# A change to a kernel

A Trainium2 kernel in raw Bass. Each change is traced through the code before it is run; then its result is given, and at the end why.

## The inputs

The reference program's inputs, by name, type and shape:

~~~text
x: float32 [2, 512, 128]
cond_1024: float32 [2, 128]
mask_Bx1x1xS_ff0: float32 [2, 1, 1, 512]
L0_cond_w_q: float32 [128, 128]
L0_cond_b_q: float32 [128]
L0_cond_w_k: float32 [128, 128]
L0_cond_b_k: float32 [128]
L0_cond_w_v: float32 [128, 128]
L0_cond_b_v: float32 [128]
L0_cond_w_o: float32 [128, 128]
L0_cond_b_o: float32 [128]
L0_cond_w_f1: float32 [128, 512]
L0_cond_b_f1: float32 [512]
L0_cond_w_f2: float32 [512, 128]
L0_cond_b_f2: float32 [128]
L0_cond_w_ada: float32 [128, 768]
L0_cond_b_ada: float32 [768]
L0_attn_qkv_w: float32 [192, 128]
L0_attn_qkv_alpha: float32 [192, 1]
L0_attn_bias_q: float32 [1, 16, 1, 1]
L0_attn_bias_k: float32 [1, 16, 1, 1]
L0_attn_q_alpha: float32 [1, 16, 1, 1]
L0_attn_q_zp: float32 [1, 16, 1, 1]
L0_attn_k_alpha: float32 [1, 16, 1, 1]
L0_attn_k_zp: float32 [1, 16, 1, 1]
L0_attn_v_alpha: float32 [1, 16, 1, 1]
L0_attn_v_zp: float32 [1, 16, 1, 1]
L0_attn_attn_alpha: float32 [1, 16, 1, 1]
L0_attn_attn_zp: float32 [1, 16, 1, 1]
L0_attn_proj_w: float32 [128, 64]
L0_attn_proj_b: float32 [128]
L0_attn_proj_alpha: float32 [128, 1]
L0_cond2_c_attn_w: float32 [128, 384]
L0_cond2_c_attn_b: float32 [384]
L0_cond2_c_proj_w: float32 [128, 128]
L0_cond2_c_proj_b: float32 [128]
L0_cond2_uk_w: float32 [128, 128]
L0_cond2_uk_b: float32 [128]
L0_cond2_uv_w: float32 [128, 128]
L0_cond2_uv_b: float32 [128]
L0_ffn_wqkv: float32 [2, 128, 1536]
L0_ffn_q_scale: float32 [2, 64]
L0_ffn_k_scale: float32 [2, 64]
L0_ffn_wo: float32 [2, 512, 128]
L0_ffn_ln_g: float32 [2, 128]
L0_ffn_ln_b: float32 [2, 128]
L0_ffn_w1: float32 [2, 128, 682]
L0_ffn_b1: float32 [2, 682]
L0_ffn_w2: float32 [2, 341, 128]
L0_ffn_b2: float32 [2, 128]
~~~

## The kernel

This version passes the check below. Parts that the changes do not touch are left out, as marked.

~~~python
from contextlib import ExitStack
import numpy as np
import concourse.bass as bass
from concourse import mybir
F32 = mybir.dt.float32
F16 = mybir.dt.float16
BF16 = mybir.dt.bfloat16
U8 = mybir.dt.uint8
U16 = mybir.dt.uint16
ALU = mybir.AluOpType
ACT = mybir.ActivationFunctionType
X = mybir.AxisListType.X
P = 128
B, S, D = 2, 512, 128
TB = S // P
T = B * TB
H = 16
HD = D // H
# ... lines 19 to 24 left out
DH, DHD, WINDOW, DEPTH = 8, 64, 64, 2
INNER = DH * DHD
HID = int(D * 4 * 2 / 3)
# ... lines 28 to 49 left out
def build(nc, d, out):
    with ExitStack() as ctx:
# ... lines 52 to 57 left out
        sem = Semaphores()
        count = {}
        def signal(ins, name, n=1):
# ... lines 61 to 63 left out
        ps = ctx.enter_context(nc.psum_tensor("ps", [P, 8, 512], F32))
# ... lines 65 to 69 left out
        next_row = cst[:, 2 * P + 256:3 * P + 256]
        next_tile = cst[:, 3 * P + 256:4 * P + 256]
        ident = cst[:, 0:P]
# ... lines 73 to 77 left out
        rope = sb("rope", [P, 4, TB, DHD])
# ... lines 79 to 84 left out
        staged = sb("staged", [P, 2, 1024], F16)
        o_tok = sb("o_tok", [P, T, D])
        small = {}
        def sm(name, n=T):
            if name not in small:
                small[name] = sb("s_" + name, [P, n])
            return small[name][:, :]
# ... lines 92 to 144 left out
        qkvD = carve([T, 3 * INNER], start=0)
        qTD = carve([INNER // P, T * P])
        kTD = carve([INNER // P, T * P])
        oTD = carve([INNER // P, T * P])
        sqD = oTD.rearrange("p a b -> p (a b)").rearrange("p (n c) -> p n c", n=TB)
        probTD = carve([2, 512])
        gateT = carve([2, 512], start=0)
        hidTD = carve([3, T * P], start=8192)
# ... lines 153 to 156 left out
        w_h1 = sb("w_h1", [P, DEPTH, 2 * HID])
        w_h2 = sb("w_h2", [P, DEPTH, 3, D])
        ropeL = sb("ropeL", [P, 4, TB, DHD])
        TURN = {n: i for i, n in enumerate(("a", "ao", "m", "b", "bo", "c", "co", "d0", "e0", "d1", "e1"))}
# ... lines 161 to 171 left out
        def twice_a(engine, b, copy):
            for i, (pad, pairs) in enumerate(((padq, ((0, 1), (2, 3))), (padk, ((0, 2), (1, 3))))):
                a = pad[:, TB * b:TB * b + TB, :].rearrange("p t (h s e) -> p t h s e", s=4, e=HD)
                for (src, dst), name in zip(pairs, ("highA", "lowA")):
                    engine.wait_ge(sem[name], 2 * b + i + 1)
                    copy(a[:, :, :, dst, :], a[:, :, :, src, :]).then_inc(sem[f"twiceA{b}"], 1)
        def keys_and_values_b(engine, b, copy):
            r = slice(TB * b, TB * b + TB)
# ... lines 180 to 182 left out
            for i in range(2):
                copy(pads[:, :, :, i, :], k).then_inc(sem[f"kvB{b}"], 1)
            copy(vB[:, r, :, 0:HQ], v).then_inc(sem[f"kvB{b}"], 1)
# ... lines 186 to 191 left out
        def again_c(engine, b, copy):
            for k, (pad, slots) in enumerate(((padqC, Q_SLOTS), (padkC, K_SLOTS))):
                a = pad[:, TB * b:TB * b + TB, :].rearrange("p t (h s) -> p t h s", h=H)
                for i in range(2):
                    engine.wait_ge(sem["partC"], 6 * b + 3 * k + i + 1)
                    first = slots[i][0]
                    for c in slots[i][1:]:
                        copy(a[:, :, :, c:c + HD], a[:, :, :, first:first + HD]).then_inc(sem[f"againC{b}"], 1)
        def place(tile):
            return {3: (0, 0), 2: (1, 0), 0: (1, 384), 1: (2, 0)}[tile]
        def at(tile):
# ... lines 203 to 213 stand in the diff
            return ps[:, 6 * (u % 2):6 * (u % 2) + 2, 0:256].rearrange("p j (a k) -> p j a k", k=P)
        def rope_terms(engine, t0, n, i, t1, t2, step):
            q = qkvD[:, t0:t0 + n, 512 * i:512 * i + 512].rearrange("p t (h c) -> p t h c", h=DH)
            def tab(k, a, w):
                return ropeL[:, k, t0 % TB:t0 % TB + n, a:a + w].unsqueeze(2).to_broadcast([P, n, DH, w])
            step(engine.tensor_tensor(t1, q, tab(2 * i, 0, 64), ALU.mult))
            step(engine.tensor_tensor(t2[:, :, :, 0:32], q[:, :, :, 32:64], tab(2 * i + 1, 0, 32), ALU.mult))
            step(engine.tensor_tensor(t2[:, :, :, 32:64], q[:, :, :, 0:32], tab(2 * i + 1, 32, 32), ALU.mult))
            return engine.tensor_tensor(q if i == 0 else t1, t1, t2, ALU.add)
        def scale_k(engine, t0, n, t1):
# ... lines 224 to 229 stand in the diff
            return a.unsqueeze(2).to_broadcast([P, a.shape[1], k])
        block = ctx.enter_context(nc.Block())
        @block.sync
        def _(sp):
# ... lines 234 to 252 left out
            load(rope[:, :, :, :], d["rope"].rearrange("k (t p) c -> p k t c", p=P), "w2_in")
            load(b1T[:, :, :], d["b1T"], "w3_in")
            for l in range(DEPTH):
                load(w_d1[:, l, :], d["wqkv"][l], "w3_in")
                load(w_do[:, l, :, :], d["wo"][l].rearrange("(c p) n -> p c n", p=P), "w3_in")
                load(w_h1[:, l, :], d["w1"][l], "w3_in")
                load(w_h2[:, l, 0:2, :], d["w2"][l, 0:2 * P].rearrange("(c p) n -> p c n", p=P), "w3_in")
                load(w_h2[0:HID - 2 * P, l, 2, :], d["w2"][l, 2 * P:HID], "w3_in")
# ... lines 261 to 265 left out
        def _(pool):
            def step(ins, name="pool_step"):
                pool.wait_ge(sem[name], signal(ins, name))
# ... lines 269 to 275 left out
            for b in range(B):
                pool.wait_ge(sem["hfA"], b + 1)
                r = slice(TB * b, TB * b + TB)
                nc.gpsimd.tensor_tensor(vA[:, r, :, 0:HD], z[:, r, 2 * D:3 * D].rearrange("p t (h e) -> p t h e", e=HD),
                                        sm("one", T * H).rearrange("p (t h) -> p t h", h=H)[:, r, :].unsqueeze(3)
                                        .to_broadcast([P, TB, H, HD]), ALU.mult).then_inc(sem["vA"], 1)
# ... lines 282 to 317 left out
            mask = maskT[:, :].unsqueeze(2).unsqueeze(3).to_broadcast([P, T, H, 1])
# ... lines 319 to 324 left out
            for b in range(B):
                pool.wait_ge(sem["qC"], b + 1)
                r = slice(TB * b, TB * b + TB)
                nc.gpsimd.tensor_tensor(zsq[:, r, D:2 * D], z[:, r, 0:D], per_tile(img[:, b, 0:D], TB), ALU.mult)\
                    .then_inc(sem["zimg"], 1)
                nc.gpsimd.tensor_copy(vC[:, r, :, 0:HD], z[:, r, 2 * D:3 * D].rearrange("p t (h e) -> p t h e", e=HD))\
# ... lines 331 to 338 stand in the diff
                if t % TB:
# ... lines 340 to 348 stand in the diff
                        if u % 2 == 0:
                            mixed_values(l, TB * b + u // 2)
                        pool.wait_ge(sem["ratesD"], U + 1)
                        rs = sm("rsD", 16)[:, 4 * (U % 4):4 * (U % 4) + 4]
                        nc.gpsimd.tensor_tensor(prob_d(U), prob_d(U), per_row(rs, P), ALU.mult).then_inc(sem["normD"], 1)
        @block.scalar
        def _(act):
# ... lines 356 to 360 left out
            def squares(src, t, out, name):
                nc.scalar.activation(wide["sq"][:, t, :], src[:, t, :], ACT.Square, accum_out=sm(out)[:, t:t + 1])\
# ... lines 363 to 392 left out
            def copy_half(p, half, rows=P):
                act.wait_ge(sem["turned"], 2 * TURN[p] + half + 1)
                nc.scalar.activation(uT[0:rows, half * 512:half * 512 + 512], ps[0:rows, 6 + half, :], ACT.Copy)\
                    .then_inc(sem["turned_copied"], 1)
            def copy_shifted(l, half):
                c = half * 512
                act.wait_ge(sem["turned"], 2 * TURN[f"d{l}"] + half + 1)
                nc.scalar.activation(uT[0:64, c:c + 512], ps[0:64, 6 + half, :], ACT.Copy)
                nc.scalar.activation(uT[64:P, c + 1:c + 512], ps[64:P, 6 + half, 0:511], ACT.Copy)\
                    .then_inc(sem["turned_copied"], 1)
# ... lines 403 to 438 left out
            for n in range(B * 4 * TB):
                for half in range(2):
# ... lines 441 to 443 left out
                    nc.scalar.activation(prob[:, n % 2, half * 1024:half * 1024 + 1024],
                                         ps[:, 2 * half:2 * half + 2, :], ACT.Exp,
                                         scale=HD ** -0.5).then_inc(sem["expA"], 1)
# ... lines 447 to 450 left out
            for half in range(2):
                for t in range(TB * half, TB * half + TB):
# ... lines 453 to 455 left out
                    nc.scalar.activation(wide["sq"][:, 4 * (t % 2):4 * (t % 2) + 4, :].rearrange("p a b -> p (a b)"),
                                         hid1[:, t, :], ACT.Square, accum_out=sm("f2")[:, t:t + 1]).then_inc(sem["f2"], 1)
                for g in range(4 * half, 4 * half + 4):
                    act.wait_ge(sem["h1_T"], g + 1)
                    nc.scalar.activation(hid1T[:, g % 4, (g // 4) * 512:(g // 4) * 512 + 512],
                                         ps[:, 6 + g % 2, :], ACT.Copy).then_inc(sem["h1_uT"], 1)
# ... lines 462 to 466 left out
            def codes_half(m):
# ... lines 468 to 470 left out
                copy_codes(lambda o, a: nc.scalar.activation(o, a, ACT.Copy), m, 0).then_inc(sem["ptcB0"], 1)
            for n in range(B * H):
                for j in range(4):
# ... lines 474 to 478 left out
                    nc.scalar.activation(prob[:, n % 2, j * 512:j * 512 + 512], ps[:, j, :], ACT.Exp,
                                         bias=sm("nmB", 8)[:, c:c + 1],
                                         accum_out=sm("sumB", 8)[:, c:c + 1]).then_inc(sem["expB"], 1)
# ... lines 482 to 489 left out
            for n in range(B * H + 1):
                b, h = divmod(n, H)
                if n < B * H:
                    for i, qt in enumerate((3, 2, 0, 1)):
# ... lines 494 to 499 left out
                        nc.scalar.activation(probC[:, n % 2, at(qt):at(qt) + w], ps[:, bank, col:col + w], ACT.Exp,
                                             bias=nmx[:, TB * b + qt, h:h + 1]).then_inc(sem["expC"], 1)
                if n >= 1:
# ... lines 503 to 510 left out
                    nc.scalar.activation(prob_t(m), ps[:, 3:5, :].rearrange("p a b -> p (a b)"), ACT.Copy).then_inc(sem["ptC_A"], 1)
                if n >= 1 and n % H == 0:
                    b = n // H - 1
                    act.wait_ge(sem["imx"], b + 1)
                    nc.scalar.activation(eimg[:, TB * b:TB * b + TB, :], simg[:, TB * b:TB * b + TB, :], ACT.Exp)\
# ... lines 516 to 518 left out
            for l in range(DEPTH):
                def squares_d(b):
                    r = slice(TB * b, TB * b + TB)
                    act.wait_ge(sem["devD"], B * l + b + 1)
                    nc.scalar.activation(sqL[:, r, :], devL[:, r, :], ACT.Square).then_inc(sem["lnsq"], 1)
                def roots_d(b):
# ... lines 525 to 534 stand in the diff
                    act.wait_ge(sem["d_mm"], T * l + t + 1)
                    k = 3 * (t % 2)
                    nc.scalar.activation(qkvD[:, t, :], ps[:, k:k + 3, :].rearrange("p a b -> p (a b)"), ACT.Copy)\
                        .then_inc(sem["d_ev"], 1)
                    if t >= TB:
                        act.wait_ge(sem["d_ss"], T * l + t - 3)
                    act.wait_ge(sem["d_ev"], T * l + t + 1)
# ... lines 542 to 583 stand in the diff
                gates(0, 0)
                gates(0, 1)
                squares_d(1)
# ... lines 587 to 592 left out
        def _(dve):
            V = nc.vector
            def step(ins, name="dve_step"):
                dve.wait_ge(sem[name], signal(ins, name))
            def free(ins, name="dve_step"):
                signal(ins, name)
# ... lines 599 to 602 left out
            def mul(o, a, b, name="dve_step"):
                step(V.tensor_tensor(o, a, b, ALU.mult), name)
            def add(o, a, b, name="dve_step"):
                step(V.tensor_tensor(o, a, b, ALU.add), name)
            def ts(o, a, s1, op1, s2=None, op2=None, name="dve_step"):
# ... lines 608 to 611 left out
            def stt(o, a, s1, b, op1, op2, name="dve_step"):
                step(V.scalar_tensor_tensor(out=o, in0=a, scalar=s1, in1=b, op0=op1, op1=op2), name)
            def total(o, a, name="dve_step"):
# ... lines 615 to 648 left out
            def modulate(p, sc, sh):
# ... lines 650 to 653 left out
                for b in range(B):
# ... lines 655 to 657 left out
                    dve.wait_ge(sem["dve_step"], count["dve_step"])
# ... lines 659 to 701 left out
            def put_o(l, t):
                dve.wait_ge(sem["pvD"], T * 2 * l + 2 * t + 2)
                free(V.tensor_copy(oTD[:, :, t * P:t * P + P], ps[:, 4 + t % 2, :].rearrange("p (a b) -> p a b", b=P)),
                     "o_D")
# ... lines 706 to 825 left out
            def scale_b(b):
                if b == 0:
                    dve.wait_ge(sem["dve_step"], count["dve_step"])
# ... lines 829 to 874 left out
            for n in range(B * H + 5):
                if n < B * H:
                    for half in range(2):
# ... lines 878 to 881 left out
                        free(V.tensor_reduce(sm("nmB", 8)[:, c:c + 2], ps[:, 2 * half:2 * half + 2, :], X, ALU.max,
                                             negate=True), "maxB")
# ... lines 884 to 956 left out
            for n in range(B * H + 4):
# ... lines 958 to 979 left out
                if 1 <= n <= B * H:
# ... lines 981 to 986 left out
                    free(V.tensor_copy(prob_v(m), ps[:, 5, 0:256]), "ptC_V")
                if n in (H + 2, B * H + 2):
                    b = n // H - 1
                    r = slice(TB * b, TB * b + TB)
                    dve.wait_ge(sem["eimg"], b + 1)
                    mul(o_tok[:, r, :].rearrange("p t (h e) -> p t h e", e=HD),
                        img[:, b, D:2 * D].rearrange("p (h e) -> p h e", e=HD).unsqueeze(1).to_broadcast([P, TB, H, HD]),
                        eimg[:, r, :].unsqueeze(3).to_broadcast([P, TB, H, HD]))
                g = (n - 6) // 4
                if n >= 6 and (n - 6) % 4 == 0:
                    dve.wait_ge(sem["pvC"], g + 1)
                    free(V.tensor_copy(oT[:, g % 2, :], ps[:, 6, :]), "oT_C")
                if n >= 7 and (n - 7) % 4 == 0:
# ... lines 1000 to 1003 left out
                    if g % 4 == 3:
# ... lines 1005 to 1008 left out
                        ob = o_tok[:, TB * b:TB * b + TB, :].rearrange("p t (h e) -> p t h e", e=HD)
                        add(ob, ob, outC[:, :, :, 0:HD])
                        mul(ob, ob, outC[:, :, :, HD].unsqueeze(3).to_broadcast([P, TB, H, HD]), "ocn")
            f, h = wide["u"], wide["x1"]
            def send(b):
                step(V.tensor_copy(h[:, TB * b:TB * b + TB, 0:64], f[:, TB * b:TB * b + TB, 0:64]), "f_mid")
# ... lines 1015 to 1021 stand in the diff
            dn, dq8 = sm("dn", 16 * T), sm("dq8", 8 * T)
            for l in range(DEPTH):
                step(V.memset(uT[64:P, 0:T * P:512], 0.0), "constants")
                for i, name in ((0, "q_scale"), (2, "k_scale")):
                    s_ = v_(name)[:, l * DHD:(l + 1) * DHD]
                    mul(ropeL[:, i], rope[:, i], per_tile(s_, TB))
                    for a in range(2):
                        mul(ropeL[:, i + 1, :, 32 * a:32 * a + 32], rope[:, i + 1, :, 32 * a:32 * a + 32],
                            per_tile(s_[:, 32 - 32 * a:64 - 32 * a], TB),
                            name="dve_step")
                def norms(t):
                    dve.wait_ge(sem["d_sq"], T * l + t + 1)
                    free(V.tensor_reduce(sm("dss", 16 * T)[:, 16 * t:16 * t + 16],
                                         sqD[:, t % TB, :].rearrange("p (n c) -> p n c", c=DHD), X, ALU.add), "d_ss")
                def factors(b):
                    dve.wait_ge(sem["d_n"], B * l + b + 1)
                    d_ = dn[:, 64 * b:64 * b + 64]
                    ts(d_, d_, 1e-12, ALU.max)
# ... lines 1040 to 1061 stand in the diff
                    ts(sm("s1")[:, r], sm("s1")[:, r], 1.0 / D, ALU.mult)
                    step(V.tensor_tensor(devL[:, r, :], h[:, r, :], per_row(sm("s1")[:, r]), ALU.subtract), "devD")
                def variance(b):
                    r = slice(TB * b, TB * b + TB)
                    dve.wait_ge(sem["lnsq"], B * l + b + 1)
                    total(sm("var")[:, r], sqL[:, r, :])
                    ts(sm("var")[:, r], sm("var")[:, r], 1.0 / D, ALU.mult, 1e-5, ALU.add, "lnvar")
                def normalise(b):
                    r = slice(TB * b, TB * b + TB)
                    dev = devL[:, r, :]
                    dve.wait_ge(sem["lnstd"], B * l + b + 1)
                    recip(sm("std")[:, r], sm("std")[:, r])
                    for t in range(TB * b, TB * b + TB):
                        free(V.scalar_tensor_tensor(out=devL[:, t, :], in0=devL[:, t, :], scalar=sm("std")[:, t:t + 1],
# ... lines 1076 to 1143 stand in the diff
                    r = slice(TB * b, TB * b + TB)
                    dve.wait_ge(sem["g_mm"], B * l + b + 1)
                    step(V.tensor_tensor(f[:, r, :], f[:, r, :], ps[:, 5 - b, :].rearrange("p (t c) -> p t c", t=TB),
                                         ALU.add), "g_ev")
                    add(f[:, r, :], f[:, r, :], per_tile(v_("b2")[:, l * D:(l + 1) * D], TB), "f_ready")
# ... lines 1149 to 1155 stand in the diff
                gated(0, 1)
                variance(1)
# ... lines 1158 to 1164 left out
        def _(pe):
            M = nc.tensor.matmul
            def transposes(p, src, rows=P, tiles=range(T)):
                for t in tiles:
                    ins = nc.tensor.transpose(ps[0:rows, 6 + t // 4, (t % 4) * P:(t % 4) * P + P], src(t), ident)
                    if t % 4 == 3:
                        ins.then_inc(sem["turned"], 1)
            def project(p, lhs, rhs, n, chunks=1):
                for t in range(T):
                    if t % 4 == 0 and p != "f":
                        pe.wait_ge(sem["turned_copied"], 2 * TURN[p] + t // 4 + 1)
                    if t >= 6:
                        pe.wait_ge(sem["taken"], projected(p, t - 6))
                    for c in range(chunks):
                        ins = M(ps[:, t % 6, 0:n], lhs(t, c), rhs(c), start=(c == 0), stop=(c == chunks - 1))
                    ins.then_inc(sem["projected"], 1)
            def keep_busy(n):
                for _ in range(n):
                    M(ps[:, 5, :], ones16[:, :], ones16[:, 0:1].to_broadcast([P, 512]), start=True, stop=True)
# ... lines 1184 to 1359 left out
            for b in range(B):
                M(ps[:, 2 + b, 0:2 * D], cond_b[:, b, :], w_img[:, :], start=True, stop=True).then_inc(sem["imgP"], 1)
# ... lines 1362 to 1424 left out
            for n in range(B * H + 4):
# ... lines 1426 to 1435 left out
                if n + 1 < B * H:
                    s_c(n + 1, slice(0, 1))
# ... lines 1438 to 1446 left out
            transposes("co", lambda t: o_tok[:, t, :])
# ... lines 1448 to 1450 left out
            for l in range(DEPTH):
                for t in range(T):
# ... lines 1453 to 1461 left out
                    if t % TB == 0:
                        pe.wait_ge(sem["turned_copied"], 2 * TURN[f"d{l}"] + t // TB + 1)
                        if l == 0:
                            pe.wait_ge(sem["taken"], projected("co", T - 1))
                    if t >= 2:
                        pe.wait_ge(sem["d_ev"], T * l + t - 1)
# ... lines 1468 to 1502 stand in the diff
                          start=True, stop=False)
                    for a in range(2):
                        for half in range(2):
                            for j in range(2):
                                r, pair = slice(64 * j, 64 * j + 64), 2 * (u % 2) + a
                                q = qTD[r, pair, t * P + WINDOW * half:t * P + WINDOW * half + WINDOW]
                                o = scores_d(u)[WINDOW * half:WINDOW * half + WINDOW, j, a, :]
                                k = kTD[r, pair, t * P:t * P + P]
                                if half == 0:
                                    if t % TB:
                                        M(o[:, WINDOW:P], q, kTD[r, pair, t * P - WINDOW:t * P], start=False, stop=False)
                                    o, k = o[:, 0:WINDOW], k[:, 0:WINDOW]
                                ins = M(o, q, k, start=False, stop=(a == 1))
                    ins.then_inc(sem["sD"], 1)
                def pv_d(t, v):
                    for half in range(2):
                        rows = slice(0, WINDOW if half == 0 and t % TB == 0 else P)
                        for a in range(2):
                            for j in range(2):
                                pair, c = 2 * (v % 2) + a, P * (2 * j + a) + WINDOW * half
                                values = 2 * INNER * half + DHD * (2 * pair + j)
                                o = P * pair + WINDOW * half
# ... lines 1525 to 1565 stand in the diff
                def hidden(b, c):
# ... lines 1567 to 1576 stand in the diff
                    pe.wait_ge(sem["hg"], 3 * (B * l + b + 1))
                    for tt in range(TB):
                        for c in range(3):
                            w = CHUNK[c]
                            ins = M(ps[:, 5 - b, tt * P:tt * P + P], hidTD[0:w, c, 512 * b + tt * P:512 * b + tt * P + P],
# ... lines 1582 to 1585 left out
                shift_rows(1)
# ... lines 1587 to 1593 left out
def rope_tables():
# ... lines 1595 to 1601 left out
    scale = (base[None, :] ** power[:, None]).astype(f)
# ... lines 1603 to 1605 left out
    return np.stack([both(cos * scale, cos * scale), both(-sin * scale, sin * scale),
# ... lines 1607 to 1650 left out
~~~

## The check

Each version is built for the chip and then run in the instruction-level simulator with its race detector on. The run must end, and the outputs must be finite and agree with the reference within bounds. A version can fail by a data race, a semaphore race, a deadlock, NaN or inf, wrong values, a read of memory that it has not written, or a refusal by the build. The simulator fills memory that was never written with NaN and refuses most reads of bytes that still belong to an earlier tile. The race detector takes semaphore waits and drains, with what follows from them, as order. Queue order serves between TensorE's matmuls and transposes, except in the row-tile case below; on another engine it does not order a compute instruction's write after an earlier compute instruction's read, whatever the distance. It also counts as data races, when nothing orders them, two engines on one PSUM bank and 32-partition quadrant, reads included; two matmuls from different row tiles of one tiling mode into one bank and quadrant; and two Pool instructions in which different Q7 cores both read or both write the same 16 partitions, the cores being counted from each operand's start partition. A wait on an engine's compute instruction covers its earlier compute instructions. Most reads of SBUF or PSUM bytes last written under another tensor's name are refused, padding included.

## Change 1, to the kernel above

~~~diff
--- before.py
+++ after.py
@@ -203,11 +203,16 @@
             bank, col = place(tile)
             return 512 * bank + col
         nmx, simg, eimg = (sm(n, T * H).rearrange("p (t h) -> p t h", h=H) for n in ("nmx", "simg", "eimg"))
-        S_BANKS = (0, 1, 6, 7)
         devL = o_tok[:, :, :]
         sqL = staged[:, :, :].bitcast(F32).rearrange("p a (b c) -> p (a b) c", c=D)
-        def evacuate_qk(copy, b, i):
-            return copy((qTD, kTD)[i // 4][:, i % 4, b * 512:b * 512 + 512], ps[:, S_BANKS[i % 4], :])
+        UNITS = 2 * T
+        PIECES = 4
+        def turned_piece(p, i):
+            return (kTD, qTD)[i // 2][:, 2 * (i % 2):2 * (i % 2) + 2, 2 * P * p:2 * P * p + 2 * P]
+        def shifted_d(b):
+            return ps[:, 7, 0:256] if b else ps[:, 1, 256:512]
+        def spare_d(s):
+            return ps[:, 6 * s:6 * s + 2, 256:512]
         def prob_d(U):
             return (wide["sq"], wide["dev"])[U // 2 % 2][:, 4 * (U % 2):4 * (U % 2) + 4, :]
         def scores_d(u):
@@ -224,6 +229,10 @@
             k = qkvD[:, t0:t0 + n, 512:1024].rearrange("p t (h c) -> p t h c", h=DH)
             factor = sm("dn", 16 * T)[:, 16 * t0:16 * t0 + 16 * n].rearrange("p (t k h) -> p t k h", t=n, k=2)[:, :, 1, :]
             return engine.tensor_tensor(k, t1, factor.unsqueeze(3).to_broadcast([P, n, DH, DHD]), ALU.mult)
+        def rotated_k(p):
+            if p == 0:
+                return kTD[:, 0, :].rearrange("p (t h c) -> p t h c", t=2, h=DH)
+            return kTD[:, 2:4, 512:1024].rearrange("p t (h c) -> p t h c", h=DH)
         def per_tile(a, n=T):
             return a.unsqueeze(1).to_broadcast([P, n, a.shape[1]])
         def per_row(a, k=D):
@@ -331,8 +340,7 @@
                     .then_inc(sem["vC"], 1)
             again_c(pool, 1, nc.gpsimd.tensor_copy)
             def mixed_values(l, t):
-                b = t // TB
-                pool.wait_ge(sem["qkT_D"], 8 * (B * l + b) + 4)
+                pool.wait_ge(sem["qkT_D"], PIECES * (T // 2 * l + t // 2 + 1))
                 if T * l + t:
                     pool.wait_ge(sem["normD"], 2 * (T * l + t))
                 step(nc.gpsimd.tensor_copy(qkvD[0:WINDOW, t, 0:INNER], qkvD[0:WINDOW, t, 2 * INNER:3 * INNER]), "mixD")
@@ -340,9 +348,9 @@
                     step(nc.gpsimd.tensor_copy(qkvD[WINDOW:P, t, 0:INNER], qkvD[WINDOW:P, t - 1, 2 * INNER:3 * INNER]), "mixD")
             for l in range(DEPTH):
                 pool.wait_ge(sem["d_dn"], B * l + 1)
-                for t in (0, 2):
-                    r1 = qTD[:, t // 2, :].rearrange("p (t h c) -> p t h c", t=2, h=DH)
-                    scale_k(nc.gpsimd, t, 2, r1).then_inc(sem["rope0"], 1)
+                for p in range(2):
+                    pool.wait_ge(sem["ropeK"], 2 * l + p + 1)
+                    scale_k(nc.gpsimd, 2 * p, 2, rotated_k(p)).then_inc(sem["keys0"], 1)
                 for b in range(B):
                     for u in range(TB * 2):
                         U = T * 2 * l + TB * 2 * b + u
@@ -525,10 +533,10 @@
                     r = slice(TB * b, TB * b + TB)
                     act.wait_ge(sem["lnvar"], B * l + b + 1)
                     nc.scalar.activation(sm("std")[:, r], sm("var")[:, r], ACT.Sqrt).then_inc(sem["lnstd"], 1)
-                def turned_qk(b):
-                    for i in range(8):
-                        act.wait_ge(sem["qkT_D"], 8 * (B * l + b) + i + 1)
-                        evacuate_qk(lambda o, a: nc.scalar.activation(o, a, ACT.Copy), b, i).then_inc(sem["qk_ev"], 1)
+                def turned_qk(p, i, s):
+                    n = PIECES * (T // 2 * l + p) + (i if p else (i + 2) % 4)
+                    act.wait_ge(sem["qkT_D"], n + 1)
+                    nc.scalar.activation(turned_piece(p, i), spare_d(s), ACT.Copy).then_inc(sem["qk_ev"], 1)
                 for t in range(T):
                     if t in (0, 2):
                         copy_shifted(l, t // 2)
@@ -542,42 +550,42 @@
                     nc.scalar.activation(sqD[:, t % TB, :], qkvD[:, t, 0:2 * INNER], ACT.Square).then_inc(sem["d_sq"], 1)
                     if t in (TB, T - 1):
                         if t == T - 1:
-                            turned_qk(0)
+                            for k, i in enumerate((2, 3, 0, 1)):
+                                turned_qk(0, i, 1 - k % 2)
                         b = t // (T - 1)
                         act.wait_ge(sem["d_ss"], T * l + TB * (b + 1))
                         nc.scalar.activation(sm("dn", 16 * T)[:, 64 * b:64 * b + 64], sm("dss", 16 * T)[:, 64 * b:64 * b + 64],
                                              ACT.Sqrt).then_inc(sem["d_n"], 1)
-                for b in range(B):
-                    for u in range(TB * 2 + 2):
-                        U = T * 2 * l + TB * 2 * b + u
-                        if u == TB * 2 and b == 0:
-                            turned_qk(1)
-                        if u < TB * 2:
-                            act.wait_ge(sem["maxD"], U + 1)
-                            if U >= 4:
-                                act.wait_ge(sem["ptD"], U - 3)
-                            for k in range(4):
-                                j, a = divmod(k, 2)
-                                c = 4 * (U % 4) + k
-                                h = 8 * (TB * b + u // 2) + 4 * (u % 2) + 2 * a + j
-                                nc.scalar.activation(prob_d(U)[:, k, :], scores_d(u)[:, j, a, :], ACT.Exp,
-                                                     scale=sm("dq8", 8 * T)[:, h:h + 1], bias=sm("nbD", 16)[:, c:c + 1],
-                                                     accum_out=sm("sumD", 16)[:, c:c + 1]).then_inc(sem["expD"], 1)
-                        if b == 1 and u == 6:
-                            squares_d(0)
-                        if u >= 2:
-                            v = u - 2
-                            act.wait_ge(sem["ptD"], U - 1)
-                            if U >= 4:
-                                act.wait_ge(sem["pvD"], U - 3)
-                            nc.scalar.activation(probTD[:, v % 2, :], ps[:, 2 + v % 2, :], ACT.Copy).then_inc(sem["ptcD"], 1)
+                for u in range(UNITS + 2):
+                    U = UNITS * l + u
+                    if u < UNITS:
+                        act.wait_ge(sem["maxD"], U + 1)
+                        if U >= 4:
+                            act.wait_ge(sem["ptD"], U - 3)
+                        for k in range(4):
+                            j, a = divmod(k, 2)
+                            c = 4 * (U % 4) + k
+                            h = 8 * (u // 2) + 4 * (u % 2) + 2 * a + j
+                            nc.scalar.activation(prob_d(U)[:, k, :], scores_d(u)[:, j, a, :], ACT.Exp,
+                                                 scale=sm("dq8", 8 * T)[:, h:h + 1], bias=sm("nbD", 16)[:, c:c + 1],
+                                                 accum_out=sm("sumD", 16)[:, c:c + 1]).then_inc(sem["expD"], 1)
+                    if u < UNITS - 4:
+                        turned_qk(u // 4 + 1, u % 4, u % 2)
+                    if u == UNITS - 1:
+                        squares_d(0)
+                    if u >= 2:
+                        v = u - 2
+                        act.wait_ge(sem["ptD"], U - 1)
+                        if U >= 4:
+                            act.wait_ge(sem["pvD"], U - 3)
+                        nc.scalar.activation(probTD[:, v % 2, :], ps[:, 2 + v % 2, :], ACT.Copy).then_inc(sem["ptcD"], 1)
                 def gates(b, c):
                     q = 3 * (B * l + b) + c
                     w = CHUNK[c]
                     act.wait_ge(sem["e_mm"], q + 1)
                     if q >= 2:
                         act.wait_ge(sem["hg"], q - 1)
-                    nc.scalar.activation(gateT[0:w, q % 2, :], ps[0:w, 2 * (c % 2), :], ACT.Gelu,
+                    nc.scalar.activation(gateT[0:w, q % 2, :], ps[0:w, 2 - 2 * (c % 2), :], ACT.Gelu,
                                          bias=b1T[0:w, l, 3 + c:4 + c]).then_inc(sem["gelu"], 1)
                 roots_d(0)
                 copy_half(f"e{l}", 0)
@@ -1015,7 +1023,7 @@
             def receive(l, b):
                 dve.wait_ge(sem["shift_mm"], B * l + b + 1)
                 step(V.tensor_copy(h[:, TB * b:TB * b + TB, 64:D],
-                                   ps[:, 7, 256 * (1 - b):256 * (1 - b) + 256].rearrange("p (t c) -> p t c", t=TB)))
+                                   shifted_d(b).rearrange("p (t c) -> p t c", t=TB)))
             for t in range(T):
                 dve.wait_ge(sem["projected"], projected("co", t))
                 taken(t, V.tensor_tensor(wide["u"][:, t, :], ps[:, t % 6, 0:D], v_("c_proj_b"), ALU.add))
@@ -1040,22 +1048,39 @@
                     recip(d_, d_)
                     ts(dq8[:, 32 * b:32 * b + 32].rearrange("p (t h) -> p t h", t=TB),
                        d_.rearrange("p (t k h) -> p t k h", t=TB, k=2)[:, :, 0, :], 8.0, ALU.mult, name="d_dn")
-                for t in range(TB):
+                work1 = o_tok[:, :, :].rearrange("p t c -> p (t c)").rearrange("p (t h c) -> p t h c", t=2, h=DH)
+                work2 = staged[:, :, :].bitcast(F32).rearrange("p a b -> p (a b)")\
+                    .rearrange("p (t h c) -> p t h c", t=2, h=DH)
+                def rotate(p, i, r1):
+                    q = qkvD[:, 2 * p:2 * p + 2, 512 * i:512 * i + 512].rearrange("p t (h c) -> p t h c", h=DH)
+                    def tab(k, a, w):
+                        t = 2 * p % TB
+                        return ropeL[:, k, t:t + 2, a:a + w].unsqueeze(2).to_broadcast([P, 2, DH, w])
+                    step(V.tensor_tensor(r1, q, tab(2 * i, 0, 64), ALU.mult))
+                    yield
+                    step(V.tensor_tensor(work2[:, :, :, 0:32], q[:, :, :, 32:64], tab(2 * i + 1, 0, 32), ALU.mult))
+                    step(V.tensor_tensor(work2[:, :, :, 32:64], q[:, :, :, 0:32], tab(2 * i + 1, 32, 32), ALU.mult))
+                    yield
+                    step(V.tensor_tensor(r1 if i else q, r1, work2, ALU.add),
+                         "ropeQ" if i == 0 else "ropeK" if p < 2 else "dve_step")
+                    yield
+                    if i and p >= 2:
+                        step(scale_k(V, 2 * p, 2, r1), "keys1")
+                        yield
+                def at_once(pieces):
+                    for _ in pieces:
+                        pass
+                norms(0)
+                dve.wait_ge(sem["d_ev"], T * l + 2)
+                at_once(rotate(0, 1, rotated_k(0)))
+                for t in range(1, TB):
                     norms(t)
-                    if t % 2:
-                        r1, r2 = (a[:, t // 2, :].rearrange("p (t h c) -> p t h c", t=2, h=DH) for a in (qTD, kTD))
-                        step(rope_terms(V, t - 1, 2, 1, r1, r2, step))
+                at_once(rotate(0, 0, work1))
                 factors(0)
-                for t in (0, 2):
-                    r1 = o_tok[:, :, :].rearrange("p t c -> p (t c)").rearrange("p (t h c) -> p t h c", t=2, h=DH)
-                    r2 = staged[:, :, :].bitcast(F32).rearrange("p a b -> p (a b)")\
-                        .rearrange("p (t h c) -> p t h c", t=2, h=DH)
-                    step(rope_terms(V, t, 2, 0, r1, r2, step), "ropeQ")
-                def add_o(b):
-                    r = slice(TB * b, TB * b + TB)
-                    dve.wait_ge(sem["do_mm"], T * l + TB * b + TB)
-                    add(f[:, r, :], f[:, r, :], ps[:, 5 - b, :].rearrange("p (t c) -> p t c", t=TB), "do_ev")
-                    send(b)
+                at_once(rotate(1, 1, rotated_k(1)))
+                def add_o(t, n, o):
+                    dve.wait_ge(sem["do_mm"], T * l + t + n)
+                    add(f[:, t:t + n, :], f[:, t:t + n, :], o.rearrange("p (t c) -> p t c", t=n), "do_ev")
                 def less_mean(b):
                     r = slice(TB * b, TB * b + TB)
                     total(sm("s1")[:, r], h[:, r, :])
@@ -1076,68 +1101,53 @@
                                                     in1=v_("ln_g")[:, l * D:(l + 1) * D], op0=ALU.mult, op1=ALU.mult))
                     dve.wait_ge(sem["dve_step"], count["dve_step"])
                     add(dev, dev, per_tile(v_("ln_b")[:, l * D:(l + 1) * D], TB), "lnD")
-                def late_rope():
-                    r1 = o_tok[:, :, :].rearrange("p t c -> p (t c)").rearrange("p (t h c) -> p t h c", t=2, h=DH)
-                    r2 = staged[:, :, :].bitcast(F32).rearrange("p a b -> p (a b)")\
-                        .rearrange("p (t h c) -> p t h c", t=2, h=DH)
-                    for t0, i in ((TB, 0), (TB, 1), (TB + 2, 0), (TB + 2, 1)):
-                        q = qkvD[:, t0:t0 + 2, 512 * i:512 * i + 512].rearrange("p t (h c) -> p t h c", h=DH)
-                        def tab(k, a, w):
-                            return ropeL[:, k, t0 % TB:t0 % TB + 2, a:a + w].unsqueeze(2).to_broadcast([P, 2, DH, w])
-                        step(V.tensor_tensor(r1, q, tab(2 * i, 0, 64), ALU.mult))
-                        yield
-                        step(V.tensor_tensor(r2[:, :, :, 0:32], q[:, :, :, 32:64], tab(2 * i + 1, 0, 32), ALU.mult))
-                        step(V.tensor_tensor(r2[:, :, :, 32:64], q[:, :, :, 0:32], tab(2 * i + 1, 32, 32), ALU.mult))
-                        yield
-                        step(V.tensor_tensor(q if i == 0 else r1, r1, r2, ALU.add), "dve_step" if i else "ropeQ")
-                        yield
-                        if i:
-                            step(scale_k(V, t0, 2, r1), "rope1")
-                            yield
                 for t in range(TB, T):
                     norms(t)
                 factors(1)
-                rest = late_rope()
-                for b in range(B):
-                    for u in range(TB * 2 + 1):
-                        U = T * 2 * l + TB * 2 * b + u
-                        if u < TB * 2:
-                            dve.wait_ge(sem["sD"], U + 1)
-                            c = 4 * (U % 4)
-                            if U >= 4:
-                                dve.wait_ge(sem["expD"], 4 * (U - 3))
-                            nm, nb = (sm(n, 16)[:, c:c + 4].rearrange("p (j a) -> p j a", j=2) for n in ("nmD", "nbD"))
-                            step(V.tensor_reduce(nm, scores_d(u), X, ALU.max, negate=True))
-                            if b == 1 and u == 5:
-                                receive(l, 0)
-                            hh = 8 * (TB * b + u // 2) + 4 * (u % 2)
-                            free(V.tensor_tensor(nb, nm, dq8[:, hh:hh + 4].rearrange("p (a j) -> p j a", j=2), ALU.mult),
-                                 "maxD")
-                        if b == 0 and u < TB * 2:
-                            next(rest, None)
-                        if u >= 1:
-                            dve.wait_ge(sem["expD"], 4 * U)
-                            c = 4 * ((U - 1) % 4)
-                            if U >= 5:
-                                dve.wait_ge(sem["normD"], U - 4)
-                            free(V.reciprocal(sm("rsD", 16)[:, c:c + 4], sm("sumD", 16)[:, c:c + 4]), "ratesD")
-                        if b == 0 and u < TB * 2:
-                            next(rest, None)
-                        if u >= 5 and u % 2:
-                            put_o(l, TB * b + (u - 5) // 2)
-                        if b == 1 and u == 2:
-                            add_o(0)
-                        if b == 1 and u == 6:
-                            less_mean(0)
-                        if b == 1 and u == 7:
-                            variance(0)
-                    put_o(l, TB * b + TB - 2)
-                    put_o(l, TB * b + TB - 1)
+                def later_rotations():
+                    yield from rotate(1, 0, work1)
+                    for p in (2, 3):
+                        yield from rotate(p, 1, work1)
+                        yield from rotate(p, 0, work1)
+                rest = later_rotations()
+                next(rest)
+                for u in range(UNITS + 1):
+                    U = UNITS * l + u
+                    if u < UNITS:
+                        dve.wait_ge(sem["sD"], U + 1)
+                        c = 4 * (U % 4)
+                        if U >= 4:
+                            dve.wait_ge(sem["expD"], 4 * (U - 3))
+                        nm, nb = (sm(n, 16)[:, c:c + 4].rearrange("p (j a) -> p j a", j=2) for n in ("nmD", "nbD"))
+                        step(V.tensor_reduce(nm, scores_d(u), X, ALU.max, negate=True))
+                        if u in (12, 13):
+                            add_o(2 * (u - 12), 2, ps[:, 6 * (u % 2), 256:512])
+                        if u == 14:
+                            receive(l, 0)
+                        hh = 8 * (u // 2) + 4 * (u % 2)
+                        free(V.tensor_tensor(nb, nm, dq8[:, hh:hh + 4].rearrange("p (a j) -> p j a", j=2), ALU.mult),
+                             "maxD")
+                        if u == 13:
+                            send(0)
+                    next(rest, None)
+                    if u >= 1:
+                        dve.wait_ge(sem["expD"], 4 * U)
+                        c = 4 * ((U - 1) % 4)
+                        if U >= 5:
+                            dve.wait_ge(sem["normD"], U - 4)
+                        free(V.reciprocal(sm("rsD", 16)[:, c:c + 4], sm("sumD", 16)[:, c:c + 4]), "ratesD")
+                    next(rest, None)
+                    if u >= 5 and u % 2:
+                        put_o(l, (u - 5) // 2)
+                    if u == 14:
+                        less_mean(0)
+                variance(0)
+                put_o(l, T - 2)
                 def gated(b, c):
                     q = 3 * (B * l + b) + c
                     w = CHUNK[c]
                     dve.wait_ge(sem["gelu"], q + 1)
-                    free(V.scalar_tensor_tensor(out=hidTD[0:w, c, 512 * b:512 * b + 512], in0=ps[0:w, 2 * (c % 2) + 1, :],
+                    free(V.scalar_tensor_tensor(out=hidTD[0:w, c, 512 * b:512 * b + 512], in0=ps[0:w, 3 - 2 * (c % 2), :],
                                                 scalar=b1T[0:w, l, c:c + 1], in1=gateT[0:w, q % 2, :],
                                                 op0=ALU.add, op1=ALU.mult), "hg")
                 def finish(b):
@@ -1149,7 +1159,9 @@
                     if l + 1 == DEPTH:
                         add(wide["dev"][:, r, :], f[:, r, :], x[:, r, :], "result")
                 normalise(0)
-                add_o(1)
+                put_o(l, T - 1)
+                add_o(TB, TB, ps[:, 0, :])
+                send(1)
                 gated(0, 0)
                 receive(l, 1)
                 less_mean(1)
@@ -1468,35 +1480,31 @@
                     for i in range(3):
                         ins = M(ps[:, 3 * (t % 2) + i, :], tile_T(t), w_d1[:, l, 512 * i:512 * i + 512], start=True, stop=True)
                     ins.then_inc(sem["d_mm"], 1)
-                def turn_qk(b):
-                    pe.wait_ge(sem[f"rope{b}"], 2 * (l + 1))
-                    pe.wait_ge(sem["ropeQ"], 4 * l + 2 * (b + 1))
-                    if b == 0:
-                        pe.wait_ge(sem["d_ev"], T * (l + 1))
-                        pe.wait_ge(sem["turned_copied"], 2 * TURN[f"d{l}"] + 2)
-                    for i in range(8):
-                        if i >= 4:
-                            pe.wait_ge(sem["qk_ev"], 8 * (B * l + b) + i - 3)
-                        for tt in range(TB):
-                            c = 512 * (i // 4) + P * (i % 4)
-                            ins = nc.tensor.transpose(ps[:, S_BANKS[i % 4], tt * P:(tt + 1) * P],
-                                                      qkvD[:, TB * b + tt, c:c + P], ident)
-                        ins.then_inc(sem["qkT_D"], 1)
-                def project_o(t):
-                    pe.wait_ge(sem["o_D"], T * l + TB * (t // TB) + TB)
+                def turn_piece(p, i, s):
+                    if i < 2:
+                        pe.wait_ge(sem[f"keys{p // 2}"], 2 * l + p % 2 + 1)
+                    else:
+                        pe.wait_ge(sem["ropeQ"], T // 2 * l + p + 1)
+                    for k in range(2):
+                        for tt in range(2):
+                            c = 512 * (1 - i // 2) + P * (2 * (i % 2) + k)
+                            ins = nc.tensor.transpose(spare_d(s)[:, k, P * tt:P * tt + P], qkvD[:, 2 * p + tt, c:c + P], ident)
+                    ins.then_inc(sem["qkT_D"], 1)
+                def project_o(t, o):
+                    pe.wait_ge(sem["o_D"], T * l + t + 1)
                     for c in range(4):
-                        ins = M(ps[:, 5 - t // TB, (t % TB) * P:(t % TB) * P + P], oTD[:, c, t * P:(t + 1) * P],
+                        ins = M(o, oTD[:, c, t * P:(t + 1) * P],
                                 w_do[:, l, c, :], start=(c == 0), stop=(c == 3))
                     ins.then_inc(sem["do_mm"], 1)
                 def shift_rows(b):
                     pe.wait_ge(sem["f_mid"], B * l + b + 1)
-                    c, t0 = 256 * (1 - b), TB * b
+                    t0 = TB * b
                     f = wide["u"]
-                    M(ps[:, 7, c:c + 256], next_row, f[:, t0:t0 + TB, 64:D], start=True, stop=False)
-                    M(ps[:, 7, c + 64:c + 256], next_tile, f[:, t0:t0 + TB - 1, 64:D], start=False, stop=True)\
+                    M(shifted_d(b), next_row, f[:, t0:t0 + TB, 64:D], start=True, stop=False)
+                    M(shifted_d(b)[:, 64:256], next_tile, f[:, t0:t0 + TB - 1, 64:D], start=False, stop=True)\
                         .then_inc(sem["shift_mm"], 1)
-                def s_d(b, u):
-                    t = TB * b + u // 2
+                def s_d(u):
+                    t = u // 2
                     m = P * (u % (2 * TB) < 2)
                     for j in range(2):
                         M(ps[:, 6 * (u % 2) + j, 0:256], identb[:, :], dmask[:, m:m + P].unsqueeze(1).to_broadcast([P, 2, P]),
@@ -1525,41 +1533,54 @@
                                 ins = M(ps[64 * j:64 * j + 64, 4 + t % 2, o:o + WINDOW], qkvD[rows, t, values:values + DHD],
                                         probTD[rows, v % 2, c:c + WINDOW], start=True, stop=True)
                     ins.then_inc(sem["pvD"], 1)
-                turn_qk(0)
-                for b in range(B):
-                    pe.wait_ge(sem["qk_ev"], 8 * (B * l + b + 1))
-                    for u in range(TB * 2 + 3):
-                        U = T * 2 * l + TB * 2 * b + u
-                        if u == TB * 2 and b == 0:
-                            pe.wait_ge(sem["expD"], 4 * U)
-                            turn_qk(1)
-                        if u < TB * 2:
-                            if u >= 2:
-                                pe.wait_ge(sem["expD"], 4 * (U - 1))
-                            if b == 1 and u == 5:
-                                shift_rows(0)
-                            s_d(b, u)
-                        if b == 1 and u < TB // 2:
-                            project_o(2 * u)
-                            project_o(2 * u + 1)
-                        if 2 <= u < TB * 2 + 2:
-                            pe.wait_ge(sem["normD"], U - 1)
-                            if U >= 4:
-                                pe.wait_ge(sem["ptcD"], U - 3)
-                            for k in range(4):
-                                ins = nc.tensor.transpose(ps[:, 2 + u % 2, P * k:P * k + P], prob_d(U - 2)[:, k, :], ident)
-                            ins.then_inc(sem["ptD"], 1)
-                        if u >= 3:
-                            t = TB * b + (u - 3) // 2
-                            pe.wait_ge(sem["ptcD"], U - 2)
-                            pe.wait_ge(sem["mixD"], 2 * (T * l + t) - (B * l + b) + 1)
-                            if u % 2 and T * l + t >= 2:
-                                pe.wait_ge(sem["o_D"], T * l + t - 1)
-                            if u % 2 and t == TB + 1:
-                                pe.wait_ge(sem["do_ev"], B * l + 1)
-                            pv_d(t, u - 3)
-                for t in range(TB, T):
-                    project_o(t)
+                pe.wait_ge(sem["turned_copied"], 2 * TURN[f"d{l}"] + 2)
+                for k, i in enumerate((2, 3, 0, 1)):
+                    if k == 1:
+                        pe.wait_ge(sem["d_ev"], T * l + T - 1)
+                    if k >= 2:
+                        pe.wait_ge(sem["qk_ev"], UNITS * l + k - 1)
+                    turn_piece(0, i, 1 - k % 2)
+                pe.wait_ge(sem["d_ev"], T * (l + 1))
+                for u in range(UNITS + 3):
+                    U = UNITS * l + u
+                    if u < UNITS:
+                        if u >= 2:
+                            pe.wait_ge(sem["expD"], 4 * (U - 1))
+                            pe.wait_ge(sem["qk_ev"], UNITS * l + min(u + 3, UNITS))
+                        if u % 4 == 0:
+                            pe.wait_ge(sem["qk_ev"], UNITS * l + u + 4)
+                        if u < UNITS - 4:
+                            turn_piece(u // 4 + 1, u % 4, u % 2)
+                        if u in (12, 13):
+                            for k in range(2):
+                                project_o(2 * (u - 12) + k, ps[:, 6 * (u % 2), 256 + P * k:256 + P * k + P])
+                        if u >= 14:
+                            pe.wait_ge(sem["do_ev"], 3 * l + u - 13)
+                        if u == 14:
+                            shift_rows(0)
+                        s_d(u)
+                    if 2 <= u < UNITS + 2:
+                        pe.wait_ge(sem["normD"], U - 1)
+                        if U >= 4:
+                            pe.wait_ge(sem["ptcD"], U - 3)
+                        for k in range(4):
+                            ins = nc.tensor.transpose(ps[:, 2 + u % 2, P * k:P * k + P], prob_d(U - 2)[:, k, :], ident)
+                        ins.then_inc(sem["ptD"], 1)
+                    if u >= 3:
+                        t = (u - 3) // 2
+                        b = t // TB
+                        pe.wait_ge(sem["ptcD"], U - 2)
+                        pe.wait_ge(sem["mixD"], 2 * (T * l + t) - (B * l + b) + 1)
+                        if u % 2 and T * l + t >= 2:
+                            pe.wait_ge(sem["o_D"], T * l + t - 1)
+                        pv_d(t, u - 3)
+                    if u >= UNITS:
+                        if u == UNITS:
+                            pe.wait_ge(sem["expD"], 4 * (U - 1))
+                            pe.wait_ge(sem["lnsq"], B * l + 1)
+                        t = TB + u - UNITS
+                        project_o(t, ps[:, 0, P * (t - TB):P * (t - TB) + P])
+                project_o(T - 1, ps[:, 0, 3 * P:4 * P])
                 def turn_e(b):
                     pe.wait_ge(sem["lnD"], B * l + b + 1)
                     transposes(f"e{l}", lambda t: devL[:, t, :], tiles=range(TB * b, TB * b + TB))
@@ -1567,10 +1588,12 @@
                     q = 3 * (B * l + b) + c
                     w = CHUNK[c]
                     pe.wait_ge(sem["turned_copied"], 2 * TURN[f"e{l}"] + b + 1)
+                    if c == 1:
+                        pe.wait_ge(sem["do_ev"], 3 * (l + 1))
                     if q >= 2:
                         pe.wait_ge(sem["hg"], q - 1)
                     for a in (1, 0):
-                        ins = M(ps[0:w, 2 * (c % 2) + 1 - a, :], w_h1[:, l, HID * a + P * c:HID * a + P * c + w],
+                        ins = M(ps[0:w, 3 - 2 * (c % 2) - a, :], w_h1[:, l, HID * a + P * c:HID * a + P * c + w],
                                 uT[:, 512 * b:512 * b + 512], start=True, stop=True)
                     ins.then_inc(sem["e_mm"], 1)
                 def down(b):
~~~

### Trace

1. Hunks in order.
- Helpers: `S_BANKS`, `evacuate_qk` go; `turned_piece` (kTD for i<2, qTD for i≥2), `shifted_d` (bank 1 columns 256:512, bank 7 columns 0:256), `spare_d(s)` (banks 6s, 6s+1, columns 256:512).
- `rotated_k`: scratch in kTD.
- Pool: new `qkT_D` wait; `scale_k` waits `ropeK`, increments `keys0`.
- ACT: `turned_qk(p,i,s)`; one loop of 16 units; `gates` bank `2-2*(c%2)`.
- DVE: `receive`, `rotate`, `add_o(t,n,o)`, unit loop, `gated` bank, new tail.
- PE: `turn_piece`, `project_o(t,o)`, `shift_rows`, unit loop, `hidden` banks.

2. Names. `ropeK`, `keys0`, `keys1` are new; the body of `Semaphores` is left out. Shapes: `rotated_k(0)` is 1024 elements as [2,8,64]; `rotated_k(1)` is `kTD[:, 2:4, 512:1024]`, [2,8,64]. All PSUM operands are on PE, ACT and DVE, fp32.

3. Counts per layer. `ropeK` 2, `ropeQ` 4 (p=0,1,2,3 in order), `keys0` 2, `keys1` 2, `qkT_D` 4+12=16, `qk_ev` 16, `do_ev` 3, `f_mid` 2. The waits `2*l+p%2+1`, `4*l+p+1`, `3*l+u-13`, `3*(l+1)` match. For p=0 the order is (2,3,0,1), and `(i+2)%4` gives 0,1,2,3. It matches PE.

4. Does the generator finish in time? Yields: rotate(1,0) 1–3; K of p=2 4–7; Q 8–10; K of p=3 11–14; Q 15–17. One `next` comes before the loop and two per unit, so unit u runs yields 2u+2 and 2u+3. `ropeQ`=2 at u=0, `keys1`=1 at u=2, `ropeQ`=3 at u=4 (before the `expD` wait), `keys1`=2 at u=6 (first), `ropeQ`=4 at u=7. PE needs them at u=2, 4, 6, 8, 10, each before `s_d(u)`. Every producer sits in an earlier DVE unit, so no cycle. `work1`/`work2` alias `devL`/`sqL`, first rewritten at u=14, well after yield 17.

5. Prologue banks. Piece k=0 writes banks 6,7 after `turned_copied`, which follows ACT's copies of them. k=1 writes banks 0,1 after `d_ev ≥ 8l+7`, the copy of t=6 out of banks 0:3. k=2 waits `qk_ev` 1, k=3 waits 2: same s as two pieces earlier. ACT reaches `turned_qk(0,…)` at t=7 after its own `d_ev` 8, and `keys0`=1 needs `ropeK` 1 and `factors(0)`, which needs `d_n` 1 from t=4. No cycle.

6. Is kTD scratch overwritten early? Piece (0,0) writes `kTD[:,0:2,0:256]` over `rotated_k(0)`; PE waited `keys0` 1, which Pool's reading instruction increments. `rotated_k(1)` covers columns 512:1024 of chunks 2,3, written by piece (2,1) at u=5; PE waited `keys0 ≥ 2l+2` at u=0. For l=1, DVE's write into kTD follows `pvD` and `g_mm` waits, later than every layer-0 `s_d`.

7. Score banks in the loop, s=u%2. PE at u≥2 waits `expD ≥ 4(U-1)` (Exp of unit u-2) and `qk_ev ≥ u+3`. ACT's copy at unit u' brings the count to u'+5, so u+3 is the copy of u-2, same banks. u=0 waits 4, covering u=1 too. u=12 waits 16. ACT's copy at u follows `maxD U+1`, hence `s_d(u)` and DVE's reduce, so no second engine holds the bank. `s_d` opens with `start=True`, which by the Trainium skill, "PSUM — Partial Sum Buffer", clears bits and keeps data; the transposed piece survives. `s_d(4)` needs p=1 complete: count 8, the wait `u+4`.

8. Pool `mixed_values` overwrites Q columns after `qkT_D ≥ 4(4l+t//2+1)`, all four pieces of pair t//2. For t=2 that is PE at u=3, which needs `normD` 2 earlier, already given by Pool at u=0,1. Pool reaches t=2 at its u=4. Closed by that wait.

9. u=12,13: `project_o` writes bank 0 / bank 6 columns 256:512, waiting `o_D` t+1. t=3 needs `put_o(l,3)` at DVE u=11, which needs `pvD` 8, `pv_d(3,7)` at PE u=10. Fine. `add_o` reads the bank after `sD U+1` and before `maxD`, so ACT's Exp starts after it: a wait on `maxD` covers DVE's earlier instructions. PE u=14 waits `do_ev` 1, u=15 waits 2.

10. u=14: `shift_rows(0)` writes bank 1, after `expD` of unit 12; `f_mid` from `send(0)` at u=13 follows `add_o`, a `step`. `receive(l,0)` reads bank 1 after `sD` 15 and before `maxD`. Bank 1 is next written by `hidden` c=1 (banks 0,1), after `do_ev ≥ 3(l+1)`.

11. u=16: `project_o(4, ps[:,0,0:128])`. Earlier users of bank 0: Exp of unit 14, covered by `expD ≥ 4*(U-1)` = 60. DVE's reduce of unit 14 precedes it. `lnsq` wait: `squares_d(0)` at ACT u=15 needs `devD` from `less_mean(0)` at DVE u=14; it does not depend on PE u=16. The groups t=4..7 run one after another, so each `start=True` finds the prior group closed. `oTD` aliases `sqD`, last read by `norms`, earlier on DVE.

12. Tail order. `project_o(6)` at u=18 needs `o_D` 7: `put_o(l,6)` after `variance(0)`, needing `pvD` 14 from u=16. In the loop `put_o` runs u=5..15, t=0..5. `project_o(7)` needs `put_o(l,7)`, after `normalise(0)`, which needs `lnstd` from `roots_d(0)`; ACT gets there after its u=17 copy, needing `ptD` at PE u=17. `pv_d(7,…)` at u=17 waits `o_D` 6. No cycle. `add_o(4,4,bank 0)` waits `do_mm` 8.

13. `turn_e(0)` writes bank 6 after `lnD`. Last readers: Exp of unit 15 (banks 6,7), before `roots_d(0)` on ACT, which `lnstd` covers. `shift_rows(1)` writes bank 7 columns 0:256 after `f_mid` 2, later still. `turn_e(1)` into bank 7 waits `lnD` of b=1, after `receive(l,1)`.

14. `hidden(0,0)` writes banks 2,3 (a=1 gives 2, the Gelu bank; a=0 gives 3, matching `gated`). Earlier readers are ACT's `probTD` copies at u=16,17; PE waited `ptcD ≥ U-2` = 16 at u=18, all of them. c=1: banks 0,1 match `2-2` and `3-2`. For b=1, c=0: q=3 uses banks 2,3, last used by q=2 (b=0, c=2), while the printed wait is `hg ≥ q-1` = 2, covering only q=1. The expression `c % 2` is unchanged in parity, so the same reuse existed on banks 0,1; the call order and `turned_copied` for e-half 1 decide it: that copy follows `lnD` of b=1, and where `gated(0,2)` stands against `normalise(1)` is left out. The diff does not move either.

15. Removed waits. `do_ev` before `pv_d` guarded bank 5 against `add_o(0)`; no projection lands there now. `down` writes banks 5-b after `hg`, on DVE after both final `put_o`. `prob_d` slots keep their `ptD` wait, and the loop is now continuous with the same U offsets. DVE's later rotations read tiles 4–7 after `norms(7)` (`d_sq`, after `d_ev` 8); Q writes in place follow ACT's squares the same way. `rotate(1,1)` follows `norms(3)`. Rewrites of `work1` follow `step` waits.

16. Weighing. No unordered pair, count mismatch or cycle was found in the printed lines. The riskiest new access is `project_o` into bank 0 at u=16 and the pieces sharing score banks; `expD ≥ 4*(U-1)` and `qk_ev ≥ u+3` close them. The forecast is a pass, with a bank race as the residual risk.

Verdict before the run: it passes the check (chance of passing: 77 in 100).

### Result

The version passed the check. It also gave the right result on a Trainium2 chip.

## Why change 1 passed

A near version failed with a data race:

~~~text
PsumBankConflict: PSUM bank conflict (core 0): Activation READ(ps) and the earlier DVE READ(ps) both use PSUM bank 0, partitions 0-31, and nothing orders them: the earlier instruction is DVE instruction #918 and engine Activation is only synchronized with DVE instructions through #917.
Prior Instruction I-4179 : DVE TensorTensor wait:S[do_mm]>=2 out=[dt.float32@u_set:[[1024, 128], [1, 256]]] in=[dt.float32@u_set:[[1024, 128], [1, 256]], dt.float32@ps_set+256:[[4096, 128], [1, 256]]] op=AluOpType.add  update:S[do_ev]++1
[cut]
~~~

From that version to this one:

~~~diff
--- before.py
+++ after.py
@@ -1121,14 +1121,13 @@
                         nm, nb = (sm(n, 16)[:, c:c + 4].rearrange("p (j a) -> p j a", j=2) for n in ("nmD", "nbD"))
                         step(V.tensor_reduce(nm, scores_d(u), X, ALU.max, negate=True))
+                        if u in (12, 13):
+                            add_o(2 * (u - 12), 2, ps[:, 6 * (u % 2), 256:512])
+                        if u == 14:
+                            receive(l, 0)
                         hh = 8 * (u // 2) + 4 * (u % 2)
                         free(V.tensor_tensor(nb, nm, dq8[:, hh:hh + 4].rearrange("p (a j) -> p j a", j=2), ALU.mult),
                              "maxD")
-                        if u == 12:
-                            add_o(0, 2, ps[:, 0, 256:512])
                         if u == 13:
-                            add_o(2, 2, ps[:, 6, 256:512])
                             send(0)
-                        if u == 14:
-                            receive(l, 0)
                     next(rest, None)
                     if u >= 1:
~~~

The tightest place is units 12 to 14 of DVE's loop, where columns 256:512 of a score bank are read while ACT is about to read columns 0:256 with Exp. That Exp waits for `maxD` at `U + 1`. Its other wait, on `ptD`, belongs to an older unit.

This version puts `add_o(2 * (u - 12), 2, ps[:, 6 * (u % 2), 256:512])` and `receive(l, 0)` ahead of the instruction that increments `maxD`. By the check's rule, a wait on an engine's compute instruction covers its earlier compute instructions, so Exp starts after those reads.

The near version issued them after `maxD`. The message names I-4179, with `wait:S[do_mm]>=2`, `ps_set+256` and `do_ev`. That is `add_o(0, 2, ps[:, 0, 256:512])` at u=12, DVE instruction #918, and Activation was synchronized only through #917, likely the `maxD` instruction. The Activation read is likely the Exp of unit 12. The reads of bank 6 at u=13 and bank 1 at u=14 had the same exposure (not run).

The deciding rule is stated in the message and in the Trainium skill, "PSUM — Partial Sum Buffer": two engines on one bank and quadrant collide, read against read and on disjoint columns too. Before the change, `add_o` read banks 5 and 4, which hold no scores.

The trace in hindsight. Step 9 decided it, by placing `add_o` before `maxD`; step 10 did the same for `receive`. Step 16 ranked other accesses as riskier.

Step 6, "columns 512:1024 … written by piece (2,1)": that piece writes 512:768, and piece (3,1) at u=9 writes 768:1024. The same `keys0` wait covers both.

Step 8, "needs `normD` 2 earlier": `turn_piece` at u=3 precedes that wait, so only `normD` 1, from u=2, is needed.

Steps 2, 13 and 14 rested on left-out lines: `Semaphores` and the order of the tail calls. The run shows that the new semaphore names build. It also shows that the race detector finds q=3's reuse of banks 2 and 3 ordered.

To carry over. When a change parks data in the spare columns of a PSUM bank that another engine also reads, check that each new read is issued before the compute instruction whose semaphore releases that other engine, or is covered by another wait, as `qk_ev` covers the copies of the pieces here. Disjoint columns and read against read give no protection.
